# A change to a kernel

A Trainium2 kernel in raw Bass. Each change is traced through the code before it is run; then its result is given, and at the end why.

## The inputs

The reference program's inputs, by name, type and shape:

~~~text
L0_attn_x: float32 [4, 2048, 256]
L0_attn_Wq_down: float32 [256, 1024]
L0_attn_Wk_down: float32 [256, 1024]
L0_attn_Wv_down: float32 [256, 1024]
L0_attn_Wq_up_c: float32 [64, 8]
L0_attn_Wq_up_e: float32 [64, 8]
L0_attn_Wk_up_c: float32 [64, 8]
L0_attn_Wk_up_e: float32 [64, 8]
L0_attn_Wv_up: float32 [64, 16]
L0_attn_Wc: float32 [256, 256]
L0_ffn_Wr: float32 [256, 8]
L0_ffn_br: float32 [8]
L0_ffn_W1: float32 [8, 256, 512]
L0_ffn_b1: float32 [8, 512]
L0_ffn_W2: float32 [8, 512, 256]
L0_ffn_b2: float32 [8, 256]
~~~

## The kernel

This version passes the check below. Parts that the changes do not touch are left out, as marked.

~~~python
from contextlib import ExitStack
import math
import concourse.bass as bass
from concourse import mybir
P = 128
B, T, C = 4, 2048, 256
H, L, DH = 16, 64, 16
DHE = DH // 2
E, F = 8, 512
EPS = 1e-5
TB = 512
TILES = TB // P
CH = T // TB
NB = B * CH
QT = T // P
CC = C // P
HP = H // 2
GH = 4
HG = H // GH
# ... lines 20 to 23 left out
TOP = 2
# ... lines 25 to 29 left out
AX = mybir.AxisListType
# ... lines 31 to 33 left out
I32 = mybir.dt.int32
RSQRT_MAGIC = float(0x5F3759DF)
class Steps:
    def __init__(self, engine, sem, base=0):
        self.engine, self.sem, self.base, self.n = engine, sem, base, 0
    def done(self, instruction):
        instruction.then_inc(self.sem, 1)
        self.n += 1
        self.engine.wait_ge(self.sem, self.base + self.n)
def row_stats(nc, steps, x, stats, mv):
    for j in range(TILES):
        last = nc.vector.bn_stats(stats[:, j, :], x[:, j, :])
    steps.done(last)
    for j in range(TILES):
        last = nc.vector.bn_aggr(mv[:, j, :], stats[:, j, :])
# ... lines 49 to 57 left out
        steps.done(nc.vector.scalar_tensor_tensor(out=tmp[:, :], in0=tmp[:, :], scalar=-0.5, in1=var[:, :],
                                                  op0=ALU.mult, op1=ALU.mult))
        steps.done(nc.vector.scalar_tensor_tensor(out=rstd, in0=tmp[:, :], scalar=1.5, in1=rstd,
                                                  op0=ALU.add, op1=ALU.mult))
# ... lines 62 to 77 left out
        def sb(name, shape, dt):
            return ctx.enter_context(nc.sbuf_tensor(name, shape, dt))
        def sem(name):
            return ctx.enter_context(nc.semaphore(name))
        def bank(name):
            return ctx.enter_context(nc.psum_tensor(name, [P, 512], F32))
        ident = sb("ident1", [P, P], F32)
# ... lines 85 to 93 left out
        xn = sb("xn", [P, 2, TILES, C], F32)
# ... lines 95 to 97 left out
        rstd = sb("rstd", [P, 2, 2 * TILES], F32)
        shift = sb("shift", [P, 2, 2 * TILES], F32)
# ... lines 100 to 122 left out
        scale_made = sem("scale_made1")
        dve_step = sem("dve_step1")
        xn_made = sem("xn_made1")
# ... lines 126 to 143 left out
        block = ctx.enter_context(nc.Block())
# ... lines 145 to 218 left out
            def normalise(n):
                act.wait_ge(scale_made, n // 2 + 1)
                if n >= 2:
                    act.wait_ge(xt_turned, CC * (n - 1) + PRIMED)
                for j in range(TILES):
                    at = n % 2 * TILES + j
                    last = nc.scalar.activation(xn[:, n % 2, j, :], xin[:, n % XAHEAD, j, :], ACT.Identity,
                                                scale=rstd[:, n // 2 % 2, at:at + 1],
                                                bias=shift[:, n // 2 % 2, at:at + 1])
                last.then_inc(xn_made, 1)
# ... lines 229 to 383 left out
STACK = 3 * DH
ROWS = STACK + PARTS
HALF_ROWS = 64
EARLY = 12
# ... lines 388 to 396 left out
STEP_LOW = [max(0, kt - c * TILES) * P for _, c, kt in STEP_LIST]
# ... lines 398 to 402 left out
    groups, at = [], 0
# ... lines 404 to 413 left out
    for i, (w, late) in enumerate(turns):
        tiles = range(EARLY, QT) if late else range(EARLY)
# ... lines 416 to 422 left out
    plan, mode, issued, tile_free = [], "rows", 0.0, [0.0, 0.0]
    vector = scalar = pool = 0.0
    taken, exp_end = [0.0] * SLOTS, [0.0] * 2
    outs, exp_done, masked, rows = [], [], {}, {}
# ... lines 427 to 460 left out
            drained = issued if m == mode == "rows" else max(tile_free)
# ... lines 462 to 510 left out
def attend(nc, parts_dram, v_dram, w1, w2, minus_dram, y_dram, split_dram):
# ... lines 512 to 522 left out
    with ExitStack() as ctx:
        def sb(name, shape, dt):
            return ctx.enter_context(nc.sbuf_tensor(name, shape, dt))
        def sem(name):
            return ctx.enter_context(nc.semaphore(name))
# ... lines 528 to 534 left out
        ident = sb("ident2", [P, P], F32)
# ... lines 536 to 545 left out
        ps_m = [ctx.enter_context(nc.psum_tensor(f"ps_m{i}", [P, 2, 512], F32)) for i in range(SLOTS)]
# ... lines 547 to 576 left out
        block = ctx.enter_context(nc.Block())
# ... lines 578 to 636 left out
        def _(pool):
# ... lines 638 to 663 left out
            for s, (w, c, kt) in enumerate(STEP_LIST):
# ... lines 665 to 667 left out
                for pair in range(2):
# ... lines 669 to 671 left out
                    nc.gpsimd.affine_select(out=tile, in_=tile, compare_op=ALU.is_ge, fill=0.0, base=0,
                                            pattern=[[0, 2], [1, P]], channel_multiplier=-1).then_inc(masked, 1)
# ... lines 674 to 677 left out
        def _(act):
# ... lines 679 to 681 left out
            for par in range(2):
                rows = slice(par * HALF_ROWS + STACK, par * HALF_ROWS + ROWS)
                act.dma_start(k_st[rows, :, :, :].bitcast(F32).rearrange("p u a n -> p (u a) n"),
                              ones[:, :].unsqueeze(1).broadcast_to([PARTS, BUFS * 2, T])).then_inc(ones_placed, 16)
# ... lines 686 to 710 left out
        def _(dve):
# ... lines 712 to 727 left out
            for e, ring in plan_with_ring():
# ... lines 729 to 732 left out
                elif e[0] == "chain":
                    lo, n = (EARLY, QT - EARLY) if e[2] else (0, EARLY)
# ... lines 735 to 738 left out
                elif e[0] == "turn_max":
# ... lines 740 to 747 left out
                    nc.vector.tensor_tensor(out=minus_rows[0:n, 1, :], in0=bank[0:n, 0, 0:P],
                                            in1=minus_rows[0:n, 0, :].bitcast(F32),
                                            op=ALU.subtract).then_inc(piece_taken, 1)
                elif e[0] == "turn_out":
                    c, made = e[1] % 2, e[1] // 2
                    src = ps_m[slot][:, 0, :].rearrange("p (j h d) -> p j h d", j=TILES, h=GH)
                    dve.wait_ge(piece_made, ring + 1)
                    nc.vector.reciprocal(rec[:, c, :, :], src[:, :, :, DH]).then_inc(rec_made, 1)
# ... lines 756 to 758 left out
                    nc.vector.tensor_tensor(out=y_sb[:, c, :, :, :], in0=src[:, :, :, 0:DH],
                                            in1=rec[:, c, :, :].unsqueeze(3).broadcast_to([P, TILES, GH, DH]),
                                            op=ALU.mult).then_inc(piece_taken, 1)
        @block.tensor
        def _(pe):
# ... lines 764 to 769 left out
            for e, ring in plan_with_ring():
                slot = ring % SLOTS
                if e[0] == "scores":
# ... lines 773 to 782 left out
                    for i, (s, h) in enumerate(GROUPS[k]):
                        w, c, kt = STEP_LIST[s]
                        lo = STEP_LOW[s]
# ... lines 786 to 790 left out
                elif e[0] == "sum":
# ... lines 792 to 794 left out
                    lo = STEP_LOW[s]
# ... lines 796 to 808 left out
                else:
# ... lines 810 to 827 left out
                    elif e[0] == "turn_max":
                        n = GH * (QT - EARLY if e[2] else EARLY)
                        pe.wait_ge(minus_made, turn_number(e[1], e[2]) + 1)
                        mm = nc.tensor.transpose(ps_m[slot][0:n, 0, 0:P], minus[:, 0:n], ident[:, :])
                    else:
                        pe.wait_ge(out_copied, e[1] + 1)
                        for j in range(TILES):
                            mm = nc.tensor.transpose(ps_m[slot][:, 0, j * P:(j + 1) * P],
# ... lines 836 to 852 stand in the diff
        def sem(name):
            return ctx.enter_context(nc.semaphore(name))
        def bank(name):
            return ctx.enter_context(nc.psum_tensor(name, [P, 512], F32))
        ident = sb("ident3", [P, P])
# ... lines 858 to 865 left out
        x1 = sb("x1", [P, 2, TILES, C])
        xn = sb("xn3", [P, 2, TILES, C])
# ... lines 868 to 872 left out
        shift = sb("shift3", [P, 2, TILES])
        var = sb("var3", [P, TILES])
        rstd = sb("rstd3", [P, 2, TILES])
# ... lines 876 to 878 left out
        ones_b = sb("ones_b", [P, P], BF16)
        above_b = sb("above_b", [P, P], BF16)
        pattern = sb("pattern", [P, P, WORDS], I32)
# ... lines 882 to 888 left out
        hot = sb("hot", [P, 2, TILES, TOP, E], BF16)
        away = sb("away", [P, TILES])
# ... lines 891 to 896 stand in the diff
        ps_x = [bank(f"ps_x{i}") for i in range(2)]
        ps_r = bank("ps_r")
        ps_l = bank("ps_l")
        ps_c = bank("ps_c")
        ident_made = sem("ident_made3")
        weights_in = sem("weights_in3")
# ... lines 903 to 908 stand in the diff
        turned_copied = sem("turned_copied")
        mixed = sem("mixed")
# ... lines 911 to 914 left out
        scale_made = sem("scale_made")
        xn_made = sem("xn_made3")
# ... lines 917 to 920 left out
        hot_made = sem("hot_made")
        counted = sem("counted")
        counts_read = sem("counts_read")
# ... lines 924 to 928 left out
        pattern_made = sem("pattern_made")
        prefilled = sem("prefilled")
# ... lines 931 to 936 stand in the diff
            if of_x:
# ... lines 938 to 940 left out
            return before + (2 if 1 <= steps <= NB else 0)
        @block.sync
        def _(sp):
# ... lines 944 to 947 left out
            def load_chunks(k):
# ... lines 949 to 954 stand in the diff
            load_y(1)
# ... lines 956 to 961 left out
            for n in range(NB):
                if n + YB < NB:
# ... lines 964 to 979 stand in the diff
        def _(pool):
            make_identity(nc, pool, ident, ident_made)
            nc.gpsimd.memset(ones_f[:, :], 1.0).then_inc(masks_made, 1)
            nc.gpsimd.memset(ones_b[:, :], 1.0).then_inc(masks_made, 1)
            pool.wait_ge(masks_made, 2)
            for out, src in ((above_f, ones_f), (above_b, ones_b)):
                nc.gpsimd.affine_select(out=out[:, :], in_=src[:, :], compare_op=ALU.is_ge, fill=0.0, base=-1,
                                        pattern=[[1, P]], channel_multiplier=-1).then_inc(masks_made, 1)
            def scatter(n):
                pool.wait_ge(entries_made, n + 1)
                pool.wait_ge(slots_made, n + 1)
                for i in range(TOP):
                    for j in range(n * TILES, (n + 1) * TILES):
# ... lines 993 to 999 stand in the diff
        @block.scalar
        def _(act):
            act.dma_start(numbers[:, :], tile_numbers).then_inc(numbers_in, 16)
            at = 0
            def copy_turned(to):
                nonlocal at
                for a in range(CC):
                    act.wait_ge(rows_turned, at + 1)
                    nc.scalar.copy(to[:, a, :], ps_t[at % 3][:, :]).then_inc(turned_copied, 1)
                    at += 1
            def normalise(n):
# ... lines 1011 to 1030 stand in the diff
                if n == 0:
                    act.wait_ge(mixed, 2)
                    copy_turned(yt)
                if 1 <= n <= NB:
                    normalise(n - 1)
# ... lines 1036 to 1043 left out
                if 1 <= n <= NB:
                    act.wait_ge(routed, n)
                    if n > 1:
# ... lines 1047 to 1053 stand in the diff
            reduce = nc.vector.tensor_reduce
            by_token = [P, TILES, E]
            setup = Steps(dve, set_step)
            dve.wait_ge(numbers_in, 16)
            setup.done(ts(pattern[:, :, 0], numbers[:, 0:P], 1.0, float(B * T), ALU.mult, ALU.add))
            setup.done(nc.vector.memset(pattern[:, :, 1:WORDS].bitcast(F32), 0.0))
# ... lines 1060 to 1068 stand in the diff
                last = ts(lane[:, j:j + 1], ps_c[:, 0:1], float(TILES), float(j), ALU.mult, ALU.add)
            setup.done(last)
            for j in range(TILES):
                last = ts(ids[:, :].rearrange("p (n j) -> p n j", j=TILES)[:, :, j], numbers[:, 0:NB], float(TB),
                          lane[:, j:j + 1], ALU.mult, ALU.add)
# ... lines 1074 to 1082 left out
            def next_gate(instruction):
                instruction.then_inc(gate_step, 1)
                gate.n += 1
            def after_norm():
                dve.wait_ge(norm_step, norm.n)
            def after_gate():
                dve.wait_ge(gate_step, gate.n)
# ... lines 1090 to 1112 left out
            def gate_hot(m, i):
                after_gate()
                return tt(out=hot[:, m % 2, :, i, :], in0=score[:, :, :],
                          in1=top[:, :].unsqueeze(2).broadcast_to(by_token), op=ALU.is_equal)
            for n in range(NB + 2):
                normal, m = n < NB, n - 2
                logits = ps_l[:, 0:TILES * E].rearrange("p (j e) -> p j e", e=E)
# ... lines 1120 to 1126 stand in the diff
                        tt(out=x1[:, n % 2, 2 * i:2 * i + 2, :],
                           in0=ps_x[i][:, :].rearrange("p (j d) -> p j d", j=2),
                           in1=x_in[n % XB][:, 2 * i:2 * i + 2, :], op=ALU.add).then_inc(x1_made, 1)
# ... lines 1130 to 1144 left out
                if normal:
                    after_norm()
                    if n >= 2:
                        dve.wait_ge(xn_made, n - 1)
# ... lines 1149 to 1182 left out
                if m >= 0:
                    tt(out=away[:, :], in0=best[1][:, :], in1=best[0][:, :], op=ALU.subtract).then_inc(away_made, 1)
                    gate_rank()
                if normal:
                    newton_scale()
                if m >= 0:
                    gate_top()
# ... lines 1190 to 1199 stand in the diff
                    newton_scale()
                if m >= 0:
                    after_gate()
                    next_gate(nc.vector.reciprocal(share[:, :], whole[:, :]))
                if normal:
                    newton_update(n % 2)
                if m >= 0:
                    after_gate()
                    tokens = slice(m * TILES, (m + 1) * TILES)
                    nc.vector.tensor_copy(entry[:, tokens, 0, 1].bitcast(F32), share[:, :])
                    tt(out=entry[:, tokens, 1, 1].bitcast(F32), in0=ratio[:, :], in1=share[:, :],
                       op=ALU.mult).then_inc(entries_made, 1)
                if normal:
# ... lines 1213 to 1235 stand in the diff
                    nc.vector.tensor_copy(slots[:, m * TILES:(m + 1) * TILES, :], slot[:, :, :]
                                          ).then_inc(slots_made, 1)
                    dve.wait_ge(counts_read, m + 1)
        @block.tensor
        def _(pe):
# ... lines 1241 to 1275 left out
            def turn_logits(n):
# ... lines 1277 to 1279 left out
                for j in range(TILES):
                    last = nc.tensor.transpose(ps_l[:, j * E:(j + 1) * E], by_expert[:, j * P:(j + 1) * P],
                                               ident[0:E, 0:E])
                last.then_inc(logits_turned, 1)
            def count(n):
                pe.wait_ge(hot_made, n + 1)
# ... lines 1286 to 1298 stand in the diff
            nc.tensor.matmul(ps_c[:, 0:1], above_f[:, :], ones_f[:, 0:1], start=True, stop=True
                             ).then_inc(lanes_counted, 1)
# ... lines 1301 to 1304 left out
            for n in range(NB + 2):
                if n + 1 < NB:
                    mix_heads(n + 1)
                if 1 <= n <= NB:
                    pe.wait_ge(xn_made, n)
# ... lines 1310 to 1313 left out
                    turn_y(n + 2)
                if 1 <= n <= NB:
# ... lines 1316 to 1374 stand in the diff
        def sb(name, shape, dt=F32):
            return ctx.enter_context(nc.sbuf_tensor(name, shape, dt))
        def sem(name):
            return ctx.enter_context(nc.semaphore(name))
        def banks(name):
            return [ctx.enter_context(nc.psum_tensor(f"{name}{i}", [P, 512], F32)) for i in range(2)]
# ... lines 1381 to 1400 stand in the diff
        table_step = sem("table_step")
# ... lines 1402 to 1410 stand in the diff
        h_summed = sem("h_summed")
        h_made = sem("h_made")
        h_turned = sem("h_turned")
        h_hi_made = sem("h_hi_made")
        h_lo_made = sem("h_lo_made")
        y_summed = sem("y_summed")
# ... lines 1417 to 1423 stand in the diff
                if s >= LISTS:
# ... lines 1425 to 1432 stand in the diff
            sp.wait_ge(listed_rows, 16 * NT * TOP)
            for s in range(LISTS):
                load(s)
            for s in range(LISTS, TILE_COUNT):
# ... lines 1437 to 1525 stand in the diff
                dve.wait_ge(x_hi_made, s + 1)
                nc.vector.tensor_tensor(out=x_lo[:, s % 2, :], in0=ps_x[s % 2][:, 0:C],
                                        in1=x_hi[:, s % 2, :].bitcast(F32), op=ALU.subtract).then_inc(x_lo_made, 1)
            def add_bias(s, e):
                dve.wait_ge(h_summed, s + 1)
                nc.vector.tensor_tensor(out=h[:, s % 2, :], in0=ps_h[s % 2][:, :],
                                        in1=b1_sb[:, bass.ds(e, 1), :].rearrange("p a n -> p (a n)"),
                                        op=ALU.add).then_inc(h_made, 1)
            def low_hidden(s):
                dve.wait_ge(h_hi_made, s + 1)
                nc.vector.scalar_tensor_tensor(out=h_lo[:, s % 2, :], in0=ps_t[s % 2][:, :], scalar=0.0,
                                               in1=h_hi[:, s % 2, :].bitcast(F32), op0=ALU.max,
                                               op1=ALU.subtract).then_inc(h_lo_made, 1)
            def add_second_bias(s, e):
                dve.wait_ge(y_summed, s + 1)
                if s >= YBUFS:
                    dve.wait_ge(z_made, s - YBUFS + 1)
# ... lines 1543 to 1558 stand in the diff
            es = experts_at(dve, expert_of, 0)
            low_rows(0)
            dve.wait_ge(biases_in, 32)
# ... lines 1562 to 1567 left out
            for s in range(TILE_COUNT):
                if s % 2 == 0:
                    es = experts_at(dve, expert_of, s)
                if s + 2 < TILE_COUNT:
                    add_bias(s + 2, es[s % 2 + 2])
# ... lines 1573 to 1595 stand in the diff
                if s >= 2:
                    pe.wait_ge(h_made, s - 1)
                for a in range(CC):
                    chunk = bass.ds(e * CC + a, 1)
# ... lines 1600 to 1612 left out
            def second_layer(s, e):
                pe.wait_ge(h_lo_made, s + 1)
                if s >= 2:
                    pe.wait_ge(y_made, s - 1)
                for f in range(FO):
                    chunk = bass.ds(e * 2 + HALF + f // 2, 1)
                    cols, to = slice(f * P, (f + 1) * P), slice((f % 2) * C, (f % 2 + 1) * C)
# ... lines 1620 to 1623 left out
            pe.wait_ge(slots_made, NB)
# ... lines 1625 to 1645 left out
def experts_at(eng, expert_of, s):
    if s + 3 < E:
        return [s, s + 1, s + 2, s + 3]
    word = eng.value_load(expert_of[0:1, s:s + 1], min_val=0, max_val=E ** 4 - 1)
    return [word % E, word // E % E, word // (E * E) % E, word // (E * E * E)]
def transformer_block(nc, w, out):
    parts_dram = nc.dram_tensor("parts_dram", (2, PARTS, 2, DHE, H, B * T), F32).ap()
# ... lines 1653 to 1655 left out
    y_dram = nc.dram_tensor("y_dram", (B * T, C), F32).ap()
    split_dram = [nc.dram_tensor(f"split_{half}", (P, CHUNKS, WCH), F32).ap() for half in ("hi", "lo")]
    project(nc, w["L0_attn_x"], (w["L0_attn_Wq_down"], w["L0_attn_Wk_down"], w["L0_attn_Wv_down"]),
            ((w["L0_attn_Wq_up_c"], w["L0_attn_Wq_up_e"]), (w["L0_attn_Wk_up_c"], w["L0_attn_Wk_up_e"]),
# ... lines 1660 to 1666 stand in the diff
        biases = [ctx.enter_context(nc.sbuf_tensor(name, [P, E, width], F32))
                  for name, width in (("b1_sb", F), ("b2_sb", C))]
        biases_in = ctx.enter_context(nc.semaphore("biases_in"))
        slots_made = ctx.enter_context(nc.semaphore("slots_made"))
# ... lines 1671 to 1683 stand in the diff
def kernel(**inputs):
    import numpy as np
# ... lines 1686 to 1694 left out
    arrays["tile_numbers"] = np.tile(np.arange(SLOT_TILES, dtype=np.float32), (P, 1))
# ... lines 1696 to 1701 left out
~~~

## The check

Each version is built for the chip and then run in the instruction-level simulator with its race detector on. The run must end, and the outputs must be finite and agree with the reference within bounds. A version can fail by a data race, a semaphore race, a deadlock, NaN or inf, wrong values, a read of memory that it has not written, or a refusal by the build. The simulator fills memory that was never written with NaN and refuses most reads of bytes that still belong to an earlier tile. The race detector takes semaphore waits and drains, with what follows from them, as order. Queue order serves between TensorE's matmuls and transposes, except in the row-tile case below; on another engine it does not order a compute instruction's write after an earlier compute instruction's read, whatever the distance. It also counts as data races, when nothing orders them, two engines on one PSUM bank and 32-partition quadrant, reads included; two matmuls from different row tiles of one tiling mode into one bank and quadrant; and two Pool instructions in which different Q7 cores both read or both write the same 16 partitions, the cores being counted from each operand's start partition. A wait on an engine's compute instruction covers its earlier compute instructions. Most reads of SBUF or PSUM bytes last written under another tensor's name are refused, padding included.

## Change 1, to the kernel above

~~~diff
--- before.py
+++ after.py
@@ -836,17 +836,16 @@
                                                      out_sb[:, e[1] % CH, j * P:(j + 1) * P], ident[:, :])
                     mm.then_inc(piece_made, 1)
 SLOT_TILES = TOP * B * T // P + E
-PASS_TILES = (B * T + E * (P - 1)) // P
-TILE_COUNT = TOP * PASS_TILES
+TILE_COUNT = (TOP * B * T + E * (P - 1)) // P
 REGION = B * T
-LIST_ROWS = TOP * E * REGION + E * P
-WORDS = 4
+LIST_ROWS = E * REGION + E * P
+WORDS = 2
 NT = B * T // P
 WLOADS = 4
 YB = 4
 XB = 4
 def mix(nc, x, y_dram, wc, wr, br, split_dram, tile_numbers, w_sb, b1, b2, biases, biases_in, block, slots_made, scattered, numbers, run, entry, slots, rows_dram,
-        pairs_dram, list_dram):
+        list_dram, out):
     with ExitStack() as ctx:
         def sb(name, shape, dt=F32):
             return ctx.enter_context(nc.sbuf_tensor(name, shape, dt))
@@ -891,6 +890,8 @@
         ratio = sb("ratio", [P, TILES])
         share = sb("share", [P, TILES])
         whole = sb("whole", [P, TILES])
+        both = sb("both", [P, 2, TILES, E], BF16)
+        spot = sb("spot", [P, TILES, E])
         place = sb("place", [P, TILES, TOP, E])
         slot = sb("slot", [P, TILES, TOP])
         ps_t = [bank(f"ps_turn{i}") for i in range(3)]
@@ -903,6 +904,7 @@
         numbers_in = sem("numbers_in")
         y_loaded = [sem(f"y_loaded{u}") for u in range(YB)]
         x_loaded = [sem(f"x_loaded{u}") for u in range(XB)]
+        x1_stored = [sem(f"x1_stored{u}") for u in range(2)]
         rows_stored = [sem(f"rows_stored{u}") for u in range(2)]
         experts_in = sem("experts_in")
         rows_turned = sem("rows_turned")
@@ -931,6 +933,7 @@
         x_v = x.rearrange("b (c p j) d -> (b c) p j d", p=P, j=TILES)
         y_v = y_dram.rearrange("(n p j) d -> n p j d", p=P, j=TILES)
         rows_v = rows_dram[0:B * T, :].rearrange("(n p j) d -> n p j d", p=P, j=TILES)
+        out_v = out.rearrange("b (c p j) d -> (b c) p j d", p=P, j=TILES)
         def units(n, of_x):
             steps = n + 1 if of_x else n - 2
             before = 2 * 2 + sum((2 if 1 <= m <= NB else 0) + (2 if m + 2 < NB else 0) for m in range(max(steps, 0)))
@@ -949,6 +952,9 @@
                 chunks = slice(k // 2 * WLOADS, (k // 2 + 1) * WLOADS)
                 sp.dma_start(w_sb[k % 2][:, chunks, :].bitcast(F32), split_dram[k % 2][:, chunks, :]
                              ).then_inc(experts_in, 16)
+            def store_rows(n):
+                sp.wait_ge(xn_made, n + 1)
+                sp.dma_start(rows_v[n, :, :, :], xn[:, n % 2, :, :]).then_inc(rows_stored[n % 2], 16)
             load_y(0)
             sp.dma_start(wc_sb[:, :, :], wc.rearrange("(a p) n -> p a n", p=P)).then_inc(weights_in, 16)
             load_x(0)
@@ -964,16 +970,20 @@
                     sp.wait_ge(rows_turned, units(n, False) + 2)
                     load_y(n + YB)
                 sp.wait_ge(x1_made, 2 * n + 2)
-                sp.dma_start(rows_v[n, :, :, :], x1[:, n % 2, :, :]).then_inc(rows_stored[n % 2], 16)
+                sp.dma_start(out_v[n, :, :, :], x1[:, n % 2, :, :]).then_inc(x1_stored[n % 2], 16)
+                if n >= 1:
+                    store_rows(n - 1)
                 if n + XB < NB:
                     load_x(n + XB)
                 load_chunks(n)
+            store_rows(NB - 1)
             sp.wait_ge(rows_turned, units(NB - 1, False) + 2)
             for bias, to, width in ((b1, b1_sb, F), (b2, b2_sb, C)):
                 sp.dma_start(to[:, :, :].rearrange("p e n -> p (e n)"),
                              bias.rearrange("(a e) n -> a (e n)", a=1).broadcast_to([P, E * width])
                              ).then_inc(biases_in, 16)
             for u in range(2):
+                sp.wait_ge(x1_stored[u], 16 * (NB // 2))
                 sp.wait_ge(rows_stored[u], 16 * (NB // 2))
             sp.wait_ge(experts_in, 16 * NB)
         @block.gpsimd
@@ -993,7 +1003,7 @@
                         pool.indirect_dma_start(
                             list_dram[:, :], bass.IndirectOffsetOnAxis(ap=slots[:, j, i:i + 1], axis=0),
                             entry[:, j, i, :], None).then_inc(scattered, 16)
-            pool.wait_ge(prefilled, 4 * 16)
+            pool.wait_ge(prefilled, 3 * 16)
             for n in range(NB + 2):
                 if n >= 2:
                     scatter(n - 2)
@@ -1011,20 +1021,20 @@
                 act.wait_ge(scale_made, n + 1)
                 if n >= 2:
                     act.wait_ge(rows_turned, units(n - 2, True) + 2)
+                    act.wait_ge(rows_stored[n % 2], 16 * (n // 2))
                 for j in range(TILES):
                     last = nc.scalar.activation(xn[:, n % 2, j, :], x1[:, n % 2, j, :], ACT.Identity,
                                                 scale=rstd[:, n % 2, j:j + 1], bias=shift[:, n % 2, j:j + 1])
                 last.then_inc(xn_made, 1)
             act.wait_ge(pattern_made, 1)
-            act.dma_start(list_dram[0:P * P * 8, :].rearrange("(p g r) w -> p g (r w)", g=8, r=P),
-                          pattern[:, :, :].rearrange("p r w -> p (r w)").unsqueeze(1).broadcast_to([P, 8, P * WORDS])
-                          ).then_inc(prefilled, 16)
-            left = (LIST_ROWS - P * P * 8) // P
-            act.dma_start(list_dram[P * P * 8:LIST_ROWS, :].rearrange("(g r) w -> g (r w)", r=P),
-                          pattern[0:left, :, :].rearrange("p r w -> p (r w)")).then_inc(prefilled, 16)
-            spare = pattern[:, :, :].bitcast(F32).rearrange("p r w -> p (r w)")
-            act.dma_start(rows_dram[B * T:B * T + P, :], spare[:, 0:C]).then_inc(prefilled, 16)
-            act.dma_start(pairs_dram[B * T:B * T + P, :], spare).then_inc(prefilled, 16)
+            whole_fill = E * REGION // (P * P)
+            act.dma_start(list_dram[0:E * REGION, :].rearrange("(p g r) w -> p g (r w)", g=whole_fill, r=P),
+                          pattern[:, :, :].rearrange("p r w -> p (r w)").unsqueeze(1).broadcast_to(
+                              [P, whole_fill, P * WORDS])).then_inc(prefilled, 16)
+            act.dma_start(list_dram[E * REGION:LIST_ROWS, :].rearrange("(g r) w -> g (r w)", r=P),
+                          pattern[0:E, :, :].rearrange("p r w -> p (r w)")).then_inc(prefilled, 16)
+            act.dma_start(rows_dram[B * T:B * T + P, :],
+                          pattern[:, :, :].bitcast(F32).rearrange("p r w -> p (r w)")).then_inc(prefilled, 16)
             copy_turned(yt)
             act.wait_ge(weights_in, 3 * 16)
             for n in range(NB + 2):
@@ -1047,7 +1057,7 @@
                         act.wait_ge(logits_turned, n - 1)
                     nc.scalar.activation(by_expert[:, :], ps_r[0:E, :], ACT.Identity,
                                          bias=br_sb[:, 0:1]).then_inc(by_expert_made, 1)
-            act.wait_ge(prefilled, 4 * 16)
+            act.wait_ge(prefilled, 3 * 16)
         @block.vector
         def _(dve):
             tt, ts, stt = nc.vector.tensor_tensor, nc.vector.tensor_scalar, nc.vector.scalar_tensor_tensor
@@ -1060,9 +1070,8 @@
             dve.sem_inc(pattern_made, 1)
             for e in range(E):
                 last = nc.vector.memset(rank[:, e:e + 1], float(E - e))
-            for i in range(TOP):
-                for e in range(E):
-                    last = nc.vector.memset(run[:, 0, i, e:e + 1], float((i * E + e) * REGION))
+            for e in range(E):
+                last = nc.vector.memset(run[:, 0, e:e + 1], float(e * REGION))
             setup.done(last)
             dve.wait_ge(lanes_counted, 1)
             for j in range(TILES):
@@ -1120,7 +1129,7 @@
                 if normal:
                     dve.wait_ge(x_loaded[n % XB], 16 * (n // XB + 1))
                     if n >= 2:
-                        dve.wait_ge(rows_stored[n % 2], 16 * (n // 2))
+                        dve.wait_ge(x1_stored[n % 2], 16 * (n // 2))
                         dve.wait_ge(xn_made, n - 1)
                     for i in range(2):
                         dve.wait_ge(mixed, 2 * n + i + 1)
@@ -1190,10 +1199,13 @@
                 if normal:
                     newton_update(n % 2)
                 if m >= 0:
-                    gate_hot(m, 1).then_inc(hot_made, 1)
+                    next_gate(gate_hot(m, 1))
                 if normal:
                     newton_square(n % 2)
                 if m >= 0:
+                    after_gate()
+                    tt(out=both[:, m % 2, :, :], in0=hot[:, m % 2, :, 0, :], in1=hot[:, m % 2, :, 1, :],
+                       op=ALU.add).then_inc(hot_made, 1)
                     dve.wait_ge(ratio_made, m + 1)
                     next_gate(ts(whole[:, :], ratio[:, :], 1.0, None, ALU.add))
                 if normal:
@@ -1213,23 +1225,16 @@
                     after_norm()
                     stt(out=shift[:, n % 2, :], in0=mv[:, :, 0], scalar=-1.0, in1=rstd[:, n % 2, :],
                         op0=ALU.mult, op1=ALU.mult).then_inc(scale_made, 1)
-                if normal:
-                    dve.wait_ge(scale_made, n + 1)
-                    here = slice(n * TILES, (n + 1) * TILES)
-                    for word, values in ((2, rstd), (3, shift)):
-                        nc.vector.tensor_copy(entry[:, here, :, word].bitcast(F32),
-                                              values[:, n % 2, :].unsqueeze(2).broadcast_to([P, TILES, TOP]))
                 if m >= 0:
-                    dve.wait_ge(hot_made, m + 1)
                     dve.wait_ge(counted, m + 1)
-                    next_gate(tt(out=place[:, :, :, :], in0=ps_c[:, 0:TILES * TOP * E].rearrange(
-                        "p (j i e) -> p j i e", i=TOP, e=E),
-                        in1=run[:, m % 2, :, :].unsqueeze(1).broadcast_to([P, TILES, TOP, E]), op=ALU.add))
-                    tt(out=run[:, 1 - m % 2, :, :], in0=ps_c[:, TILES * TOP * E:(TILES + 1) * TOP * E].rearrange(
-                        "p (i e) -> p i e", e=E), in1=run[:, m % 2, :, :], op=ALU.add).then_inc(counts_read, 1)
+                    next_gate(tt(out=spot[:, :, :], in0=ps_c[:, 0:TILES * E].rearrange("p (j e) -> p j e", e=E),
+                                 in1=run[:, m % 2, :].unsqueeze(1).broadcast_to(by_token), op=ALU.add))
+                    tt(out=run[:, 1 - m % 2, :], in0=ps_c[:, TILES * E:(TILES + 1) * E], in1=run[:, m % 2, :],
+                       op=ALU.add).then_inc(counts_read, 1)
                     after_gate()
-                    next_gate(tt(out=place[:, :, :, :], in0=place[:, :, :, :], in1=hot[:, m % 2, :, :, :],
-                                 op=ALU.mult))
+                    next_gate(tt(out=place[:, :, :, :],
+                                 in0=spot[:, :, :].unsqueeze(2).broadcast_to([P, TILES, TOP, E]),
+                                 in1=hot[:, m % 2, :, :, :], op=ALU.mult))
                     after_gate()
                     next_gate(reduce(slot[:, :, :], place[:, :, :, :], AX.X, ALU.add))
                     after_gate()
@@ -1286,13 +1291,13 @@
                 if n >= 1:
                     pe.wait_ge(counts_read, n)
                     pe.wait_ge(slots_made, n)
-                here = hot[:, n % 2, :, :, :].rearrange("p j i e -> p j (i e)")
+                here = both[:, n % 2, :, :]
                 for j in range(TILES):
-                    nc.tensor.matmul(ps_c[:, j * TOP * E:(j + 1) * TOP * E], above_b[:, :], here[:, j, :],
+                    nc.tensor.matmul(ps_c[:, j * E:(j + 1) * E], above_b[:, :], here[:, j, :],
                                      start=(j == 0), stop=False, skip_group_check=True)
                 for j in range(TILES):
                     for to in range(j + 1, TILES + 1):
-                        last = nc.tensor.matmul(ps_c[:, to * TOP * E:(to + 1) * TOP * E], ones_b[:, :], here[:, j, :],
+                        last = nc.tensor.matmul(ps_c[:, to * E:(to + 1) * E], ones_b[:, :], here[:, j, :],
                                                 start=False, stop=True, skip_group_check=True)
                 last.then_inc(counted, 1)
             pe.wait_ge(masks_made, 4)
@@ -1316,59 +1321,49 @@
                     route(n - 1)
                     turn_logits(n - 1)
 def tiles_by_expert(nc, dve, step, numbers, counts, row_of, expert_of, space):
-    own, whole_i, tiles, ends, passed, expert, skipped, beyond, clipped, word = space
+    own, whole_i, tiles, ends, passed, expert, skipped, clipped, word = space
     tt, ts, stt = nc.vector.tensor_tensor, nc.vector.tensor_scalar, nc.vector.scalar_tensor_tensor
     steps = Steps(dve, step)
     nc.vector.memset(clipped[:, TILE_COUNT:TILE_COUNT + 3], 0.0)
-    for i in range(TOP):
-        at = i * PASS_TILES
-        nc.vector.tensor_copy(clipped[:, at:at + E], numbers[:, 0:E])
-        for e in range(E):
-            last = ts(own[:, i, e:e + 1], counts[:, i, e:e + 1], float(-(i * E + e) * REGION - 1), 0.0, ALU.add,
-                      ALU.max)
+    nc.vector.tensor_copy(clipped[:, 0:E], numbers[:, 0:E])
+    for e in range(E):
+        last = ts(own[:, e:e + 1], counts[:, e:e + 1], float(-e * REGION - 1), 0.0, ALU.add, ALU.max)
     steps.done(last)
-    steps.done(nc.vector.tensor_copy(whole_i[:, :, :], own[:, :, :]))
-    steps.done(ts(whole_i[:, :, :], whole_i[:, :, :], P.bit_length() - 1, None, ALU.logical_shift_right))
-    steps.done(nc.vector.tensor_copy(tiles[:, :, :], whole_i[:, :, :]))
+    steps.done(nc.vector.tensor_copy(whole_i[:, :], own[:, :]))
+    steps.done(ts(whole_i[:, :], whole_i[:, :], P.bit_length() - 1, None, ALU.logical_shift_right))
+    steps.done(nc.vector.tensor_copy(tiles[:, :], whole_i[:, :]))
     end, at, d = tiles, 0, 1
     while d < E:
         new = ends[at]
-        nc.vector.tensor_copy(new[:, :, 0:d], end[:, :, 0:d])
-        steps.done(tt(out=new[:, :, d:E], in0=end[:, :, d:E], in1=end[:, :, 0:E - d], op=ALU.add))
+        nc.vector.tensor_copy(new[:, 0:d], end[:, 0:d])
+        steps.done(tt(out=new[:, d:E], in0=end[:, d:E], in1=end[:, 0:E - d], op=ALU.add))
         end, at, d = new, 1 - at, 2 * d
     table = [P, MORE, E]
     number = numbers[:, 0:MORE]
-    for i in range(TOP):
-        here = slice(i * PASS_TILES + E, (i + 1) * PASS_TILES)
-        steps.done(tt(out=passed[:, :, :], in0=number.unsqueeze(2).broadcast_to(table),
-                      in1=end[:, i, :].unsqueeze(1).broadcast_to(table), op=ALU.is_ge))
-        steps.done(nc.vector.tensor_reduce(expert[:, :], passed[:, :, :], AX.X, ALU.add))
-        steps.done(tt(out=passed[:, :, :], in0=passed[:, :, :],
-                      in1=tiles[:, i, :].unsqueeze(1).broadcast_to(table), op=ALU.mult))
-        steps.done(nc.vector.tensor_reduce(skipped[:, :], passed[:, :, :], AX.X, ALU.add))
-        ts(clipped[:, here], expert[:, :], float(E - 1), None, ALU.min)
-        ts(beyond[:, :], expert[:, :], float(E), float((TOP - 1 - i) * E * REGION), ALU.is_ge, ALU.mult)
-        steps.done(tt(out=skipped[:, :], in0=number, in1=skipped[:, :], op=ALU.subtract))
-        steps.done(stt(out=skipped[:, :], in0=skipped[:, :], scalar=float(P), in1=beyond[:, :],
-                       op0=ALU.mult, op1=ALU.add))
-        steps.done(stt(out=skipped[:, :], in0=expert[:, :], scalar=float(REGION), in1=skipped[:, :],
-                       op0=ALU.mult, op1=ALU.add))
-        steps.done(ts(row_of[:, here], skipped[:, :], float(i * E * REGION + P), None, ALU.add))
+    here = slice(E, TILE_COUNT)
+    steps.done(tt(out=passed[:, :, :], in0=number.unsqueeze(2).broadcast_to(table),
+                  in1=end[:, :].unsqueeze(1).broadcast_to(table), op=ALU.is_ge))
+    steps.done(nc.vector.tensor_reduce(expert[:, :], passed[:, :, :], AX.X, ALU.add))
+    steps.done(tt(out=passed[:, :, :], in0=passed[:, :, :],
+                  in1=tiles[:, :].unsqueeze(1).broadcast_to(table), op=ALU.mult))
+    steps.done(nc.vector.tensor_reduce(skipped[:, :], passed[:, :, :], AX.X, ALU.add))
+    ts(clipped[:, here], expert[:, :], float(E - 1), None, ALU.min)
+    steps.done(tt(out=skipped[:, :], in0=number, in1=skipped[:, :], op=ALU.subtract))
+    steps.done(ts(skipped[:, :], skipped[:, :], float(P), float(P), ALU.mult, ALU.add))
+    steps.done(stt(out=row_of[:, here], in0=expert[:, :], scalar=float(REGION), in1=skipped[:, :],
+                   op0=ALU.mult, op1=ALU.add))
     nxt = [clipped[:, i:i + TILE_COUNT] for i in range(4)]
     steps.done(stt(out=word[:, :], in0=nxt[3], scalar=float(E), in1=nxt[2], op0=ALU.mult, op1=ALU.add))
     steps.done(stt(out=word[:, :], in0=word[:, :], scalar=float(E), in1=nxt[1], op0=ALU.mult, op1=ALU.add))
     steps.done(stt(out=expert_of[:, :], in0=word[:, :], scalar=float(E), in1=nxt[0], op0=ALU.mult, op1=ALU.add))
 LISTS = 14
 ROWBUFS = 12
-XBUFS = 2
-YBUFS = 4
-LAG = 2
-EARLY_ROWS = ROWBUFS - 1
-MORE = PASS_TILES - E
-def rows_landed(s):
-    early = range(PASS_TILES, PASS_TILES + EARLY_ROWS)
-    return 16 * (s // ROWBUFS + 1 + len([t for t in early if t < s and t % ROWBUFS == s % ROWBUFS]))
-def experts(nc, block, slots_made, listed_rows, w_sb, numbers, counts, entry, slots, biases, biases_in, rows_dram, pairs_dram, list_dram, out):
+YBUFS = 2
+MORE = TILE_COUNT - E
+def lists_landed(s):
+    alone = 1 if s % 2 == 0 and s == TILE_COUNT - 1 else 0
+    return 32 * (s // LISTS + 1) - 16 * alone
+def experts(nc, block, slots_made, listed_rows, w_sb, numbers, counts, entry, slots, biases, biases_in, rows_dram, list_dram, out):
     w_hi, w_lo = w_sb
     FO = F // P
     with ExitStack() as ctx:
@@ -1381,20 +1376,18 @@
         b1_sb, b2_sb = biases
         ident = sb("ident5", [P, P])
         lists = sb("lists", [P, LISTS, WORDS], I32)
-        rows = sb("rows", [P, ROWBUFS, 2 * C])
+        rows = sb("rows", [P, ROWBUFS, C])
         x_hi = sb("x_hi", [P, 2, C], F32R)
         x_lo = sb("x_lo", [P, 2, C], F32R)
         h = sb("h", [P, 2, F])
         h_hi = sb("h_hi", [P, 2, F], F32R)
         h_lo = sb("h_lo", [P, 2, F], F32R)
         y = sb("y", [P, YBUFS, C])
-        xn = sb("xn5", [P, XBUFS, C])
-        late = sb("late", [P, EARLY_ROWS], I32)
         row_of = sb("row_of", [P, TILE_COUNT], I32)
         expert_of = sb("expert_of", [P, TILE_COUNT], I32)
-        space = (sb("own", [P, TOP, E]), sb("whole_i", [P, TOP, E], I32), sb("tiles", [P, TOP, E]),
-                 [sb(f"ends{i}", [P, TOP, E]) for i in range(2)], sb("passed", [P, MORE, E]),
-                 sb("expert", [P, MORE]), sb("skipped", [P, MORE]), sb("beyond", [P, MORE]),
+        space = (sb("own", [P, E]), sb("whole_i", [P, E], I32), sb("tiles", [P, E]),
+                 [sb(f"ends{i}", [P, E]) for i in range(2)], sb("passed", [P, MORE, E]),
+                 sb("expert", [P, MORE]), sb("skipped", [P, MORE]),
                  sb("clipped", [P, TILE_COUNT + 3]), sb("word", [P, TILE_COUNT]))
         ps_x, ps_h, ps_t, ps_y = (banks(name) for name in ("ps_rows", "ps_hidden", "ps_turned", "ps_out"))
         ident_made = sem("ident_made5")
@@ -1402,9 +1395,7 @@
         table_made = sem("table_made")
         list_in = [sem(f"list_in{u}") for u in range(LISTS // 2)]
         gathered = [sem(f"gathered{u}") for u in range(ROWBUFS)]
-        late_index = sem("late_index")
         scattered = [sem(f"scattered{u}") for u in range(ROWBUFS)]
-        xn_made = sem("xn_made5")
         x_turned = sem("x_turned")
         x_hi_made = sem("x_hi_made")
         x_lo_made = sem("x_lo_made")
@@ -1417,7 +1408,6 @@
         y_made = sem("y_made")
         z_made = sem("z_made")
         out_v = out.rearrange("b t c -> (b t) c")
-        halves_v = pairs_dram.rearrange("r (h d) -> (r h) d", h=2)
         @block.sync
         def _(sp):
             def load(s):
@@ -1425,8 +1415,7 @@
                     sp.wait_ge(scattered[(s - LISTS) % ROWBUFS], 16 * ((s - LISTS) // ROWBUFS + 1))
                 if s == E:
                     sp.wait_ge(table_made, 1)
-                i, t = s // PASS_TILES, s % PASS_TILES
-                row = ((i * E + t) * REGION if t < E else
+                row = (s * REGION if s < E else
                        sp.value_load(row_of[0:1, s:s + 1], min_val=0, max_val=LIST_ROWS - P))
                 sp.dma_start(lists[:, s % LISTS, :], list_dram[bass.ds(row, P), :]).then_inc(list_in[s % LISTS // 2], 16)
             sp.wait_ge(slots_made, NB)
@@ -1437,89 +1426,55 @@
                 load(s)
         @block.gpsimd
         def _(pool):
-            def free(s):
+            def gather(s):
+                pool.wait_ge(list_in[s % LISTS // 2], lists_landed(s))
                 if s >= ROWBUFS:
                     pool.wait_ge(scattered[s % ROWBUFS], 16 * (s // ROWBUFS))
-            def gather(s):
-                pool.wait_ge(list_in[s % LISTS // 2], 32 * (s // LISTS + 1))
-                free(s)
-                src, width = (rows_dram, C) if s < PASS_TILES else (pairs_dram, 2 * C)
-                pool.indirect_dma_start(rows[:, s % ROWBUFS, 0:width], None, src[:, :],
+                pool.indirect_dma_start(rows[:, s % ROWBUFS, :], None, rows_dram[:, :],
                                         bass.IndirectOffsetOnAxis(ap=lists[:, s % LISTS, 0:1], axis=0)
                                         ).then_inc(gathered[s % ROWBUFS], 16)
-            def gather_first_half(s):
-                k = s - PASS_TILES
-                pool.wait_ge(list_in[s % LISTS // 2], 32 * (s // LISTS + 1))
-                free(s)
-                pool.indirect_dma_start(rows[:, s % ROWBUFS, 0:C], None, rows_dram[:, :],
-                                        bass.IndirectOffsetOnAxis(ap=lists[:, s % LISTS, 0:1], axis=0)
-                                        ).then_inc(gathered[s % ROWBUFS], 16)
-                nc.gpsimd.tensor_scalar(late[:, k:k + 1], lists[:, s % LISTS, 0:1], 2.0, 1.0, ALU.mult, ALU.add
-                                        ).then_inc(late_index, 1)
-            def gather_second_half(s):
-                k = s - PASS_TILES
-                pool.wait_ge(late_index, k + 1)
-                pool.wait_ge(gathered[s % ROWBUFS], rows_landed(s))
-                pool.indirect_dma_start(rows[:, s % ROWBUFS, C:2 * C], None, halves_v[:, :],
-                                        bass.IndirectOffsetOnAxis(ap=late[:, k:k + 1], axis=0)
-                                        ).then_inc(gathered[s % ROWBUFS], 16)
-            def scatter(s):
+            def add_to_out(s):
+                if s:
+                    pool.wait_ge(scattered[(s - 1) % ROWBUFS], 16 * ((s - 1) // ROWBUFS + 1))
                 pool.wait_ge(z_made, s + 1)
-                to, lo = (pairs_dram, 0) if s < PASS_TILES else (out_v, C)
-                pool.indirect_dma_start(to[:, :], bass.IndirectOffsetOnAxis(ap=lists[:, s % LISTS, 0:1], axis=0),
-                                        rows[:, s % ROWBUFS, lo:2 * C], None, bounds_check=B * T - 1,
-                                        oob_is_err=False).then_inc(scattered[s % ROWBUFS], 16)
+                pool.indirect_dma_start(out_v[:, :], bass.IndirectOffsetOnAxis(ap=lists[:, s % LISTS, 0:1], axis=0),
+                                        rows[:, s % ROWBUFS, :], None, bounds_check=B * T - 1, oob_is_err=False,
+                                        compute_op=ALU.add).then_inc(scattered[s % ROWBUFS], 16)
             pool.wait_ge(slots_made, NB)
             make_identity(nc, pool, ident, ident_made)
             for s in range(ROWBUFS - 1):
                 gather(s)
             for s in range(TILE_COUNT):
-                scatter(s)
-                ahead = s + ROWBUFS - 1
-                if ahead < PASS_TILES or PASS_TILES + EARLY_ROWS <= ahead < TILE_COUNT:
-                    gather(ahead)
-                elif ahead < TILE_COUNT:
-                    gather_first_half(ahead)
-                if s == PASS_TILES - 1:
-                    for u in range(ROWBUFS):
-                        pool.wait_ge(scattered[u], 16 * len(range(u, PASS_TILES, ROWBUFS)))
-                    for ahead in range(PASS_TILES, PASS_TILES + EARLY_ROWS):
-                        gather_second_half(ahead)
+                add_to_out(s)
+                if s + ROWBUFS - 1 < TILE_COUNT:
+                    gather(s + ROWBUFS - 1)
             for u in range(ROWBUFS):
                 pool.wait_ge(scattered[u], 16 * len(range(u, TILE_COUNT, ROWBUFS)))
         @block.scalar
         def _(act):
-            def normalise(s):
-                act.wait_ge(list_in[s % LISTS // 2], 32 * (s // LISTS + 1))
-                act.wait_ge(gathered[s % ROWBUFS], rows_landed(s))
-                if s >= XBUFS:
-                    act.wait_ge(x_turned, s - XBUFS + 1)
-                nc.scalar.activation(xn[:, s % XBUFS, :], rows[:, s % ROWBUFS, 0:C], ACT.Identity,
-                                     scale=lists[:, s % LISTS, 2:3].bitcast(F32),
-                                     bias=lists[:, s % LISTS, 3:4].bitcast(F32)).then_inc(xn_made, 1)
             def high_rows(s):
                 act.wait_ge(x_turned, s + 1)
                 nc.scalar.copy(x_hi[:, s % 2, :], ps_x[s % 2][:, 0:C]).then_inc(x_hi_made, 1)
             def high_hidden(s):
                 act.wait_ge(h_turned, s + 1)
                 nc.scalar.activation(h_hi[:, s % 2, :], ps_t[s % 2][:, :], ACT.Relu).then_inc(h_hi_made, 1)
+            def share_out(s):
+                act.wait_ge(list_in[s % LISTS // 2], lists_landed(s))
+                act.wait_ge(y_made, s + 1)
+                nc.scalar.activation(rows[:, s % ROWBUFS, :], y[:, s % YBUFS, :], ACT.Identity,
+                                     scale=lists[:, s % LISTS, 1:2].bitcast(F32)).then_inc(z_made, 1)
             act.wait_ge(slots_made, NB)
-            normalise(0)
-            normalise(1)
             high_rows(0)
-            normalise(2)
             high_rows(1)
-            normalise(3)
             high_hidden(0)
             high_rows(2)
             high_hidden(1)
             for s in range(TILE_COUNT):
-                if s + 4 < TILE_COUNT:
-                    normalise(s + 4)
                 if s + 3 < TILE_COUNT:
                     high_rows(s + 3)
                 if s + 2 < TILE_COUNT:
                     high_hidden(s + 2)
+                share_out(s)
         @block.vector
         def _(dve):
             def low_rows(s):
@@ -1543,16 +1498,6 @@
                 nc.vector.tensor_tensor(out=y[:, s % YBUFS, :], in0=ps_y[s % 2][:, 0:C],
                                         in1=b2_sb[:, bass.ds(e, 1), :].rearrange("p a n -> p (a n)"),
                                         op=ALU.add).then_inc(y_made, 1)
-            def add_rows(s):
-                late_half = 16 if PASS_TILES <= s < PASS_TILES + EARLY_ROWS else 0
-                dve.wait_ge(gathered[s % ROWBUFS], rows_landed(s) + late_half)
-                dve.wait_ge(list_in[s % LISTS // 2], 32 * (s // LISTS + 1))
-                dve.wait_ge(y_made, s + 1)
-                lo = 0 if s < PASS_TILES else C
-                nc.vector.scalar_tensor_tensor(out=rows[:, s % ROWBUFS, C:2 * C], in0=y[:, s % YBUFS, :],
-                                               scalar=lists[:, s % LISTS, 1:2].bitcast(F32),
-                                               in1=rows[:, s % ROWBUFS, lo:lo + C], op0=ALU.mult, op1=ALU.add
-                                               ).then_inc(z_made, 1)
             dve.wait_ge(slots_made, NB)
             tiles_by_expert(nc, dve, table_step, numbers, counts, row_of, expert_of, space)
             dve.sem_inc(table_made, 1)
@@ -1573,23 +1518,17 @@
                 if s + 3 < TILE_COUNT:
                     low_rows(s + 3)
                 add_second_bias(s, es[s % 2])
-                if s < PASS_TILES:
-                    add_rows(s)
-                elif s >= PASS_TILES + LAG:
-                    add_rows(s - LAG)
                 if s + 2 < TILE_COUNT:
                     low_hidden(s + 2)
-            for s in range(TILE_COUNT - LAG, TILE_COUNT):
-                add_rows(s)
         @block.tensor
         def _(pe):
             def turn_rows(s):
-                pe.wait_ge(xn_made, s + 1)
+                pe.wait_ge(gathered[s % ROWBUFS], 16 * (s // ROWBUFS + 1))
                 if s >= 2:
                     pe.wait_ge(x_lo_made, s - 1)
                 for a in range(CC):
                     last = nc.tensor.transpose(ps_x[s % 2][:, a * P:(a + 1) * P],
-                                               xn[:, s % XBUFS, a * P:(a + 1) * P], ident[:, :])
+                                               rows[:, s % ROWBUFS, a * P:(a + 1) * P], ident[:, :])
                 last.then_inc(x_turned, 1)
             def first_layer(s, e):
                 pe.wait_ge(x_lo_made, s + 1)
@@ -1660,7 +1599,6 @@
              (w["L0_attn_Wv_up"],)), w["rope_cos"], w["rope_sin"], parts_dram, v_dram)
     attend(nc, parts_dram, v_dram, w["L0_ffn_W1"], w["L0_ffn_W2"], minus_dram, y_dram, split_dram)
     rows_dram = nc.dram_tensor("rows_dram", (B * T + P, C), F32).ap()
-    pairs_dram = nc.dram_tensor("pairs_dram", (B * T + P, 2 * C), F32).ap()
     list_dram = nc.dram_tensor("list_dram", (LIST_ROWS, WORDS), I32).ap()
     with ExitStack() as ctx:
         w_sb = [ctx.enter_context(nc.sbuf_tensor(f"experts_{half}", [P, CHUNKS, WCH], F32R)) for half in ("hi", "lo")]
@@ -1671,13 +1609,13 @@
         scattered = ctx.enter_context(nc.semaphore("scattered"))
         block = ctx.enter_context(nc.Block())
         numbers = ctx.enter_context(nc.sbuf_tensor("numbers", [P, SLOT_TILES], F32))
-        run = ctx.enter_context(nc.sbuf_tensor("run", [P, 2, TOP, E], F32))
+        run = ctx.enter_context(nc.sbuf_tensor("run", [P, 2, E], F32))
         entry = ctx.enter_context(nc.sbuf_tensor("entry", [P, NT, TOP, WORDS], I32))
         slots = ctx.enter_context(nc.sbuf_tensor("slots", [P, NT, TOP], I32))
         mix(nc, w["L0_attn_x"], y_dram, w["L0_attn_Wc"], w["L0_ffn_Wr"], w["L0_ffn_br"], split_dram,
-            w["tile_numbers"], w_sb, w["L0_ffn_b1"], w["L0_ffn_b2"], biases, biases_in, block, slots_made, scattered, numbers, run, entry, slots, rows_dram, pairs_dram, list_dram)
-        experts(nc, block, slots_made, scattered, w_sb, numbers, run[:, NB % 2, :, :], entry, slots, biases, biases_in, rows_dram, pairs_dram,
-                list_dram, out)
+            w["tile_numbers"], w_sb, w["L0_ffn_b1"], w["L0_ffn_b2"], biases, biases_in, block, slots_made, scattered, numbers, run, entry, slots, rows_dram, list_dram, out)
+        experts(nc, block, slots_made, scattered, w_sb, numbers, run[:, NB % 2, :], entry, slots, biases, biases_in,
+                rows_dram, list_dram, out)
 _INS = ["L0_attn_x", "L0_attn_Wq_down", "L0_attn_Wk_down", "L0_attn_Wv_down", "L0_attn_Wq_up_c",
         "L0_attn_Wq_up_e", "L0_attn_Wk_up_c", "L0_attn_Wk_up_e", "L0_attn_Wv_up", "L0_attn_Wc",
         "L0_ffn_Wr", "L0_ffn_br", "L0_ffn_W1", "L0_ffn_b1", "L0_ffn_W2", "L0_ffn_b2"]
~~~

### Trace

1. Hunks in order.
 - Constants: TILE_COUNT = (16384+1016)//128 = 135 (was 142), LIST_ROWS = 65536+1024 = 66560, WORDS 2. `pairs_dram` goes; `mix` gains `out`.
 - mix: new `both`, `spot`, `x1_stored`, `out_v`.
 - sync: x1 goes to `out`, xn goes to `rows_dram` through `store_rows`.
 - scalar: xn reuse waits on `rows_stored`; three prefills instead of four.
 - vector: one `run` per expert, the `both` sum, rstd/shift copies into `entry` removed, `place` built from `spot`.
 - tensor: `count` works on `both`.
 - tiles_by_expert: one pass.
 - experts: `lists_landed`, smaller `rows` and `y`, accumulating scatter `add_to_out`, `share_out` on ScalarE, transposes straight from `rows`.

2. Prefill. `whole_fill` = 65536/16384 = 4, so 128×4×128 rows are exactly the first 65536. The tail is 1024 rows = `pattern[0:E]`, 8×128. The spare of `rows_dram` is [128, 256], and `pattern` holds 128×2 = 256 words. The sum is three DMAs, 48 increments, matching both `3 * 16` waits. All list rows are written, and every aligned tile has fill tokens 8192..8319, inside the 8320 rows.

3. x1 and xn stores. Does anything overwrite x1 early? DVE at n=2 waits `x1_stored[0] >= 16`, which is the store of n=0, and `xn_made >= 1`; at n=15 it waits `x1_stored[1] >= 112`. xn: `normalise(2)` waits `rows_stored[0] >= 16` as well as PE's `rows_turned`. Store n+2 on one semaphore follows the completion of store n, so no two DMAs share a count. The final waits of 128 per semaphore match eight stores each.

4. Can SP stall the loop? At n=1, SP waits `x1_made >= 4`, then `store_rows(0)` waits `xn_made >= 1`. That comes from ACT's iteration 1 and needs `scale_made` 1 from DVE's iteration 0. The x and y loads are four chunks ahead. `store_rows(15)` follows the loop and waits for 16 normalisations. The wait `rows_stored[0] >= 16` at n=2 depends on SP iteration 1 only. No cycle shows.

5. Removed DVE waits. `dve.wait_ge(scale_made, n + 1)` stood after shift(n), and VectorE queue order does not order a later write of `mv` after the shift's read. In later iterations, gate and norm waits on instructions behind shift(n) cover it: for m >= 0, `next_gate(tt(out=spot...` and the following `after_gate()`. For n=0 and 1 the cover is the statistics steps of the next iteration, whose lines are left out. `rstd` and `shift` reuse is held by `xn_made`. The removed `hot_made` wait is replaced by `next_gate(gate_hot(m, 1))` plus `after_gate()`, and `counted` also follows `hot_made`.

6. `both`: [P,2,TILES,E] bf16, values 0 or 1. Its reuse at m+2 follows DVE's `counted` wait for m. PE columns: above for j at j*8; totals up to column 40 of ps_c. Only j=0 has `start`, which clears the bank's bits, so later columns overwrite first and add after. That is the zero-region rule the Trainium skill's PSUM page gives. `spot` is [P,4,8], read after `after_gate()`; broadcast to [P,4,2,8] matches `hot`. A token's two experts differ, so one shared counter per expert gives unique slots, and REGION 8192 bounds each.

7. `run` is read at m%2 and written at 1-m%2; `counts_read` is waited at the end. m=15 writes index 0, and experts takes `run[:, NB % 2, :]` = index 0.

8. Table. `own` = max(count-1, 0); shifted by 7 it gives tiles beyond the first. Total tiles lie between 128 and 135, so extra tiles are between 120 and 127 and MORE = 127 covers them. For a number past the end, expert = 8: row = 65536 + (number-total)*128 + 128, at most 65536+7*128 = 66432 = LIST_ROWS-P, exactly the `max_val`. Regular tiles give expert*8192 + (number-skipped+1)*128. `clipped` has 138 columns, so `nxt[3]` ends at 138. `steps.done` separates each dependent pair; the `clipped` write is covered by the next step.

9. `lists_landed` with an odd count. Tile 134 uses slot 8, semaphore 4, round 9: 9*32+16 = 304 = 320-16. Tile 133 is slot 7 with 132 beside it: 320. Correct. Round k+1 of a pair starts only after `scattered(s-14)`, which followed a wait for both loads of round k. No mixed count.

10. Accumulation into `out`. Is an add ordered after the x1 store? SP waits `x1_stored` for both slots before its lists; `list_in` follows that wait and the pool's `gather(0)` waits on it. Each add waits for the previous: `scattered[(s - 1) % ROWBUFS]`. The Trainium skill's DMA page says overlapping accumulates lose writes and that one DMA needs unique indices. Here a tile holds one expert's distinct tokens, and fillers above 8191 are dropped by `bounds_check`. The issuer is GpSimd, as that page requires for accumulate.

11. `rows` in place. `share_out(s)` overwrites the gathered row. PE read it in `turn_rows(s)`; `y_made(s)` follows `y_summed(s)`, later PE work, so the transpose is complete. The scatter waits `z_made`; `gather(s+11)` reuses slot s-1, whose scatter `add_to_out(s)` awaited. Lists are reloaded only after that tile's scatter, hence after ACT's scale read.

12. `y` with two buffers: `add_second_bias(s)` waits `z_made >= s-1`, so share_out(s-2). ACT reaches it after high_rows(s+1) and high_hidden(s), fed by DVE's iteration s-2: add_bias(s), low_rows(s+1). In iteration s, ACT does high_rows(s+3) and high_hidden(s+2) before waiting on y_made(s); add_bias(s+2) precedes the y addition. No cycle in the printed parts; PE's loop is left out. Gather s+11 needs lists whose scatters are three or more behind, so Pool does not stall either.

13. Memory shared between mix and experts. DVE writes `row_of` and `space` straight after `slots_made`, without a wait on `x1_stored` for chunks 14 and 15. Summing bytes per partition: ident 512, lists 112, rows 12288, x_hi to h_lo 16384, y 2048 put these tables at about 31.3 to 38.8 KB (roughly 49 to 54 before). Does x1 lie there? Mix has ident 512, then lines 858 to 865 unseen. If y_in and x_in (4×4096 each, by use) and wc (2048) precede x1, it starts near 35.4 KB, and past 39 KB if `yt` does too. xn is 8192 further, clear of the tables either way. The order is not printed, so this stays an open risk.

14. Weighing. Arithmetic, counters and chains close. The riskiest new access, the accumulate into `out`, is closed by the previous-scatter wait and SP's `x1_stored` waits. The remaining doubt is step 13, a possible data race depending on unseen allocation. The forecast is a pass.

Verdict before the run: it passes the check (chance of passing: 75 in 100).

### Result

The version passed the check. It also gave the right result on a Trainium2 chip.

## Why change 1 passed

A near version deadlocked:

~~~text
DeadlockException: Deadlock detected!
simulate(): machine quiescent with 8 timeline(s) still parked — deadlock:
  Core 0: PL is stuck at I-32165 (EventSemaphore, just before kernel.py:1430): list_in4 (Sem214) is 304 and must be >= 320. Everything found on this core that adds to it has run; SP I-30878 (DMACopy, kernel.py:1417) is the last in program order.
  Core 0: DVE is stuck at I-37255 (TensorTensor, kernel.py:1479): x_hi_made (Sem242) is 134 and must be >= 135. ACT I-33167 (TensorCopy, kernel.py:1454) would add 1, but ACT is stuck at it.
[cut]
~~~

From that version to this one:

~~~diff
--- before.py
+++ after.py
@@ -1361,4 +1361,7 @@
 YBUFS = 2
 MORE = TILE_COUNT - E
+def lists_landed(s):
+    alone = 1 if s % 2 == 0 and s == TILE_COUNT - 1 else 0
+    return 32 * (s // LISTS + 1) - 16 * alone
 def experts(nc, block, slots_made, listed_rows, w_sb, numbers, counts, entry, slots, biases, biases_in, rows_dram, list_dram, out):
     w_hi, w_lo = w_sb
@@ -1425,5 +1428,5 @@
         def _(pool):
             def gather(s):
-                pool.wait_ge(list_in[s % LISTS // 2], 32 * (s // LISTS + 1))
+                pool.wait_ge(list_in[s % LISTS // 2], lists_landed(s))
                 if s >= ROWBUFS:
                     pool.wait_ge(scattered[s % ROWBUFS], 16 * (s // ROWBUFS))
@@ -1457,5 +1460,5 @@
                 nc.scalar.activation(h_hi[:, s % 2, :], ps_t[s % 2][:, :], ACT.Relu).then_inc(h_hi_made, 1)
             def share_out(s):
-                act.wait_ge(list_in[s % LISTS // 2], 32 * (s // LISTS + 1))
+                act.wait_ge(list_in[s % LISTS // 2], lists_landed(s))
                 act.wait_ge(y_made, s + 1)
                 nc.scalar.activation(rows[:, s % ROWBUFS, :], y[:, s % YBUFS, :], ACT.Identity,
~~~

The easiest place to break was the list-load count on the last tile. `TILE_COUNT` falls from 142 to 135, an odd number, while `list_in` counts slots in pairs: `list_in[s % LISTS // 2]`. Tile 134 is slot 8, semaphore 4, round 9. Rounds 0 to 8 give 18 loads, 288; tile 134 adds 16, so the semaphore ends at 304, since no tile 135 loads slot 9. `return 32 * (s // LISTS + 1) - 16 * alone` asks for 320 - 16 = 304 there and for both loads everywhere else.

The near version asked for `32 * (s // LISTS + 1)`, which is 320. Its message says `list_in4` "is 304 and must be >= 320", with every increment already run. Pool stops at that wait, so tile 134 is never gathered. The stuck DVE wait, `x_hi_made` 134 of 135, is likely downstream: the TensorE transpose of that tile lacks `gathered`, so ScalarE's copy cannot start. `share_out` held the same wait; a run with only that one wrong is not run.

The old even count, 142, left no lone load. The rule, that a wait must not exceed the sum of its increments, comes from code and message. The accumulating adds into `out` are serialised by the wait on the previous `scattered`.

The trace in hindsight. The forecast was right. Step 9 decided it: it recounted 304 for tile 134 and 320 for tile 133, exactly the fault of the near version. Step 10 closed the other large risk with the previous-scatter wait and the `x1_stored` waits.

Step 13 is false in one figure: "roughly 49 to 54 before". The old printed buffers sum to 47,884 bytes ahead of `row_of` and the tables take 5,376 more, so about 47.9 to 53.3 KB. Its doubt about x1 under the tables rested on unprinted allocations and a guess at their order; the pass shows that the detector found no race there, and settles nothing more. Steps 5 and 12 partly rested on left-out lines, as they said.

Step 12 is also wrong in two details, though its conclusion stands. `low_rows(s+1)` does not feed `high_rows(s+1)`: it waits for it through `x_hi_made`, and the transpose before that copy waits for `low_rows(s-1)`. Lists are awaited in pairs, so when s+11 is even and not the last tile, gather s+11 also needs load s+12 and so scatter s-2, which is two behind and not three; Pool has already waited for that scatter before `add_to_out(s-1)`.

To carry over. When a change makes a tile count odd and two tiles' loads share one semaphore, recount the final value for the unpaired last tile against every wait on it. Check both consumers, here Pool's gather and ScalarE's scale read.
